# A change to a kernel

A Trainium2 kernel in raw Bass. Each change is traced through the code before it is run; then its result is given, and at the end why.

## The inputs

From the reference program:

~~~python
kernel_name = 'mk_vit_tower_cls_d1_tok_img1024_r4_9b7a0b'
~~~

The reference program's inputs, by name, type and shape:

~~~text
x: float32 [32, 3, 96, 96]
cls_tok: float32 [1, 1, 256]
L0_tok_W: float32 [768, 256]
L0_tok_b: float32 [256]
L0_tok_cls_token: float32 [1, 1, 256]
L0_tok_pos_embedding: float32 [1, 37, 256]
L0_tok_gamma: float32 [256]
L0_tok_beta: float32 [256]
L0_attn_W_in: float32 [256, 256]
L0_attn_W_k: float32 [256, 256]
L0_attn_W_v: float32 [256, 256]
L0_attn_W_q: float32 [256, 256]
L0_attn_W_beta: float32 [256, 256]
L0_attn_b_beta: float32 [8, 32]
L0_attn_W_out: float32 [256, 256]
L0_ffn_wq: float32 [256, 256]
L0_ffn_wk: float32 [256, 256]
L0_ffn_wv: float32 [256, 256]
L0_ffn_wo: float32 [256, 256]
L0_ffn_w_router: float32 [256, 8]
L0_ffn_wg: float32 [8, 256, 704]
L0_ffn_wu: float32 [8, 256, 704]
L0_ffn_wd: float32 [8, 704, 256]
L0_ffn_g1: float32 [256]
L0_ffn_g2: float32 [256]
~~~

## The kernel

This version passes the check below. Parts that the changes do not touch are left out, as marked.

~~~python
from contextlib import ExitStack
import concourse.bass as bass
from concourse import mybir
from concourse.alu_op_type import AluOpType as ALU
ACT = mybir.ActivationFunctionType
AX = mybir.AxisListType
F32 = mybir.dt.float32
BF16 = mybir.dt.bfloat16
ds = bass.ds
P = 128
IMAGES = 32
PATCHES = 36
T = PATCHES + 2
E = 256
EC = E // P
DPATCH = 768
DC = DPATCH // P
PAIRS = IMAGES // 2
SLOT = 64
TOKENS = IMAGES * T
# ... lines 21 to 23 left out
CHUNK = B8 * T
HEADS, DH = 16, 16
HG = HEADS // EC
# ... lines 27 to 31 left out
EPS_LN = 1e-5
EPS_RMS = 1e-6
class Mem:
# ... lines 35 to 42 left out
    def sb(self, name, shape, dt=F32):
        return self.stack.enter_context(self.nc.sbuf_tensor(name, shape, dt))
    def sem(self, name):
        return self.nc.alloc_semaphore(f"{self.stage}_{name}")
def pair_columns(ap, p, n=1):
    return ap[:, :, ds(p * 2 * T, 2 * T * n)].rearrange("q c (i t) -> q c i t", t=T)
def tokens_stage(nc, d, ps, h_all, zT, ident):
    GROUP = 4
    GROUPS = PAIRS // GROUP
    with Mem(nc, "tokens") as m:
# ... lines 53 to 56 left out
        add = m.sb("tok_add", [P, E])
        n1, n2 = m.sb("tok_normed", [P, GROUP, E]), m.sb("tok_scaled", [P, GROUP, E])
        stats, stats2 = m.sb("tok_stats", [P, GROUP, 6]), m.sb("tok_stats2", [P, GROUP, 6])
        mv = m.sb("tok_mv", [P, 2, GROUP, 2])
        ve, sd, rs = m.sb("tok_ve", [P, 2, GROUP]), m.sb("tok_sd", [P, 2, GROUP]), m.sb("tok_rs", [P, 2, GROUP])
        z = m.sb("tok_z", [P, GROUP, E])
        w_in, tab_in = m.sem("w_in"), m.sem("tab_in")
        x_in = [m.sem(f"x_in{s}") for s in range(GROUP)]
        add_ready, proj_done, h_ready, stats_ready, mv_ready = (m.sem(n) for n in (
            "add_ready", "proj_done", "h_ready", "stats_ready", "mv_ready"))
        ve_ready, sd_ready, rs_ready = m.sem("ve_ready"), m.sem("sd_ready"), m.sem("rs_ready")
# ... lines 68 to 85 left out
        def _(pe):
# ... lines 87 to 94 left out
            def turn(g, first):
                for s in range(GROUP):
                    pe.wait_ge(z_ready, GROUP * g + s + 1)
                    if not first:
                        pe.wait_ge(zt_out, GROUP * g + (s + 1 - GROUP))
                    for c in range(EC):
                        mm = pe.transpose(ps[:, GROUP + s, c * P:(c + 1) * P], z[:, s, c * P:(c + 1) * P], ident[:])
                    mm.then_inc(zt_done, 1)
# ... lines 103 to 112 left out
        def _(dve):
# ... lines 114 to 116 left out
            def alone(sem, value):
                dve.wait_ge(add_ready, 1)
                dve.wait_ge(sem, value)
# ... lines 120 to 158 left out
        def _(act):
# ... lines 160 to 163 left out
            def copy_out(g):
                for s in range(GROUP):
                    act.wait_ge(zt_done, GROUP * g + s + 1)
                    src = ps[:, GROUP + s, 0:E].rearrange("q (c i t) -> q c i t", c=EC, i=2)
                    for c in range(EC):
                        cp = act.activation(pair_columns(zT, GROUP * g + s)[:, c], src[:, c, :, 0:T], ACT.Copy)
# ... lines 170 to 175 left out
def projections_stage(nc, d, ps, zT, kn, qn, v_rows):
    TILES = -(-TOKENS // P)
    NV = 2 * E
    with Mem(nc, "projections") as m:
# ... lines 180 to 199 left out
        cells = [(n, c) for n in range(B4) for c in range(EC)]
        def cols(n):
# ... lines 202 to 226 left out
        def _(pe):
            pe.wait_ge(wts_in, 96)
            def product(w, src, bank, n, c):
                for k in range(EC):
                    mm = pe.matmul(ps[:, bank, 0:CHUNK], w[:, k, c * P:(c + 1) * P], src[:, k, cols(n)],
                                   start=(k == 0), stop=(k == EC - 1))
                return mm
# ... lines 234 to 298 left out
        def _(dve):
# ... lines 300 to 305 left out
            dve.wait_ge(n_ready, len(cells))
            dve.tensor_scalar(nrm[:], nrm[:], 1e-6, None, ALU.add).then_inc(e_ready, 1)
            dve.wait_ge(e_ready, 1)
            dve.reciprocal(nrm[:], nrm[:]).then_inc(r_ready, 1)
            dve.wait_ge(r_ready, 1)
            dve.wait_ge(kc_ready, len(cells))
            dve.tensor_tensor(kT[:], kT[:], nrm[:], ALU.mult).then_inc(k_ready, 1)
            for i in range(TILES):
# ... lines 314 to 318 left out
                dve.tensor_tensor(vb[0:rows, s, E:], ps[0:rows, s, E:], bb[0:rows], ALU.add).then_inc(bx_ready, 1)
                dve.tensor_copy(vb[0:rows, s, 0:E], ps[0:rows, s, 0:E]).then_inc(v_ready, 1)
                dve.wait_ge(bt_ready, i + 1)
                dve.tensor_scalar(vb[0:rows, s, E:], vb[0:rows, s, E:], 0.5, 0.5, ALU.mult, ALU.add).then_inc(b_ready, 1)
                dve.wait_ge(p0_ready, i + 1)
                dve.tensor_tensor(rest[0:rows, s], vb[0:rows, s], parts[0:rows, s, 0], ALU.subtract).then_inc(r1_ready, 1)
# ... lines 325 to 327 left out
def scan_stage(nc, d, ps, kn, qn, v_rows, o_rows):
    HALF = B8 // 2
    N = HALF * E
    LAST = T - 1
    with Mem(nc, "scan") as m:
        S = [m.sb(f"state{a}", [P, N]) for a in range(2)]
# ... lines 334 to 342 left out
        p_ready, r_done, u_ready, a_ready, s_ready, q_ready, o_done, t_ready = (
            [m.sem(f"{n}{a}") for a in range(2)] for n in (
                "p_ready", "r_done", "u_ready", "a_ready", "s_ready", "q_ready", "o_done", "t_ready"))
        beta_done, beta_ready, v1_done, o_out = (m.sem(n) for n in ("beta_done", "beta_ready", "v1_done", "o_out"))
        row_in, stored = ([m.sem(f"{n}{s}") for s in range(2)] for n in ("row_in", "stored"))
        zeroed, row_zeroed, const_in = m.sem("zeroed"), m.sem("row_zeroed"), m.sem("const_in")
# ... lines 349 to 356 left out
        def cycles(eng, cycle, first=4, last=LAST + 1):
# ... lines 358 to 365 left out
        def _(sp):
            for t, src in ((sel, "part_rows_to_block"), (neg, "minus_block_ones"), (osel, "block_sum_to_row")):
                sp.dma_start(t[:], d[src]).then_inc(const_in, 16)
            rows = v_rows.rearrange("(g b t) (a n) -> a g b t n", g=B4, t=T, a=PARTS)
            def load(t, s):
                for a in range(PARTS):
                    sp.dma_start(vrow[B4 * a:B4 * a + B4, s].rearrange("q b k m -> q b (k m)"),
                                 rows[a][:, :, ds(t, 1), :].rearrange("g b t n -> g b (t n)")).then_inc(row_in[s], 16)
# ... lines 374 to 388 left out
            for s in range(2):
                sp.wait_ge(stored[s], 16 * 4 * (T // 2))
        @block.gpsimd
        def _(pool):
            def cycle(c, s, i=None):
                for a in range(2):
                    pool.wait_ge(beta_ready, 2 * c + 1 + a)
                    if i is None and c == 0:
                        pool.wait_ge(zeroed, 2)
                    else:
                        pool.wait_ge(s_ready[a], c)
                    pool.tensor_tensor(Tb[a][:], bsb[a][:], S[a][:], ALU.mult).then_inc(t_ready[a], 1)
            cycles(pool, cycle, last=LAST)
        @block.scalar
        def _(act):
            def beta_copy(a, c, first):
# ... lines 405 to 407 left out
                act.activation(bsb[a][:], ps[:, 4:6, :].rearrange("q n x -> q (n x)"), ACT.Copy).then_inc(beta_ready, 1)
            def tanh(a, n):
                act.wait_ge(a_ready[a], n)
                act.activation(S[a][:], Tb[a][:], ACT.Tanh).then_inc(s_ready[a], 1)
# ... lines 412 to 429 left out
        def _(dve):
            for s in range(2):
                ms = dve.memset(vrow[:, s].rearrange("q b k m -> q (b k m)"), 0.0)
            ms.then_inc(row_zeroed, 1)
            for a in range(2):
                dve.memset(S[a][:], 0.0).then_inc(zeroed, 1)
            dve.wait_ge(zeroed, 2)
            def s_kn(a, c, first):
                if not first:
                    dve.wait_ge(s_ready[a], c)
                dve.tensor_tensor(st(Pb[a][:]), st(S[a][:]), vec(kn, c, a), ALU.mult).then_inc(p_ready[a], 1)
            def s_q(a, t, first):
# ... lines 442 to 444 left out
                dve.tensor_tensor(st(Qb[a][:]), st(S[a][:]), vec(qn, t, a), ALU.mult).then_inc(q_ready[a], 1)
            def update(a, t):
                dve.wait_ge(r_done[a], t + 1)
                dve.tensor_tensor(D(a), D(a), vec(kn, t, a), ALU.mult).then_inc(u_ready[a], 1)
                dve.wait_ge(u_ready[a], t + 1)
                dve.wait_ge(t_ready[a], t + 1)
                dve.tensor_tensor(Tb[a][:], ps[:, 2 * a:2 * a + 2, :].rearrange("q n x -> q (n x)"), Tb[a][:],
                                  ALU.add).then_inc(a_ready[a], 1)
            def cycle(c, s, i=None):
                front, back = i is not None or c <= LAST, i is not None or c >= 1
# ... lines 455 to 466 left out
        def _(pe):
# ... lines 468 to 484 left out
            def cycle(c, s, i=None):
                front, back = i is not None or c <= LAST, i is not None or c >= 1
# ... lines 487 to 491 left out
                if back:
                    pe.wait_ge(q_ready[0], c)
# ... lines 494 to 496 left out
                if front:
                    if back:
                        pe.wait_ge(a_ready[1], c)
                    rows(0, 1, s, 2, True).then_inc(v1_done, 1)
                if i is not None or c < LAST:
                    passes = (c + 1) // 2 if i is None else i + s
                    pe.wait_ge(row_in[1 - s], 48 * passes + 48)
                    pe.wait_ge(a_ready[0], c + 1)
# ... lines 505 to 507 left out
                if front:
                    pe.wait_ge(p_ready[1], c + 1)
                    sums(1)
                if back:
                    pe.wait_ge(q_ready[1], c)
                    outs(1, 1 - s)
            pe.wait_ge(row_in[0], 48)
            rows(1, 0, 0, 4, False).then_inc(beta_done, 1)
            rows(0, 0, 0, 0, True)
            cycles(pe, cycle)
def row(ap, p):
    return ap[:, ds(p, 1), :].rearrange("q a e -> q (a e)")
def ring(eng, step, count=PAIRS):
    for s in range(2):
        step(s, s, True)
    with eng.Fori(1, count // 2) as i:
# ... lines 524 to 563 stand in the diff
                         zero[:].rearrange("q (a e) -> q a e", a=1).broadcast_to([P, TILES, E])).then_inc(emptied, 16)
# ... lines 565 to 680 stand in the diff
        block = m.stack.enter_context(nc.Block())
        @block.sync
        def _(sp):
            for k, src in enumerate(("wq", "wk", "wq_perm", "wk_perm")):
                sp.dma_start(w[:, k], d[src]).then_inc(w_in, 16)
            sp.dma_start(cos[:], d["cos"]).then_inc(w_in, 16)
            sp.dma_start(sin[:], d["sin"]).then_inc(w_in, 16)
        @block.tensor
        def _(pe):
            pe.wait_ge(w_in, 96)
            for j, (n, c) in enumerate(cells):
                if j >= 2:
# ... lines 693 to 714 stand in the diff
            for j, (n, c) in enumerate(cells):
                for k, dst in enumerate((qr, kr)):
                    pool.wait_ge(t1_ready, 2 * j + k + 1)
                    pool.wait_ge(t2_ready, 2 * j + k + 1)
                    pool.tensor_tensor(dst[:, c, n * NW:(n + 1) * NW], t1[:, j % 2, k], t2[:, j % 2, k], ALU.add
                                       ).then_inc(r_ready, 1)
            pool.wait_ge(r_ready, 2 * len(cells))
def attention_stage(nc, d, ps, xnT, qr, kr, h_all, xh_all, ss, ident):
    W = HG * T
    with Mem(nc, "attention") as m:
        wv, wo = m.sb("wv", [P, EC, E]), m.sb("wo", [P, EC, E])
        causal = m.sb("causal", [P, T])
        hmask = m.sb("head_mask", [P, HG])
        q = m.sb("q_pair", [P, 2, EC, P])
        x = m.sb("xn_pair", [P, 2, EC, 2, 2, SLOT])
        km = m.sb("k_masked", [P, 2, EC, 2, HG, T])
        v2 = m.sb("v_blocks", [P, 2, 2, HEADS // 2, 2, DH])
        sc = m.sb("scores", [P, 2, HEADS, T])
        pr = m.sb("probs", [P, 2, HEADS, SLOT])
        pt = m.sb("probs_t", [P, 2, HEADS // 2, P])
        mx, sm, ri = m.sb("max", [P, 2, HEADS]), m.sb("sum", [P, 2, HEADS]), m.sb("inv_sum", [P, 2, HEADS])
# ... lines 736 to 741 stand in the diff
            "c_in", "zeroed", "x_ready", "q_ready", "k_ready", "v_done", "v_out", "s_done", "sc_ready", "mx_ready",
            "sub_ready", "p_ready", "sum_ready", "ri_ready", "pt_done", "pt_out", "pv_done", "at_ready", "at_done",
            "at_out", "wo_done", "hh_ready", "r_ready", "ss_ready"))
        block = m.stack.enter_context(nc.Block())
        PT, SC, VB, PV, AT, WO = 0, 2, 4, 5, 6, 7
        def cycles(eng, cycle):
            for c in range(4):
                cycle(c, c % 2, False)
            with eng.Fori(2, PAIRS // 2) as i:
                for s in range(2):
                    cycle(2 * i + s, s, True)
            cycle(PAIRS, 0, False)
            cycle(PAIRS + 1, 1, False)
        def has(c, loop, lag):
            return loop or 0 <= c - lag < PAIRS
        @block.sync
        def _(sp):
            for t, src in ((wv, "wv"), (wo, "wo"), (causal, "causal"), (hmask, "head_mask")):
# ... lines 760 to 779 stand in the diff
                mul.then_inc(k_ready, 1)
            ring(pool, prepare)
        @block.tensor
        def _(pe):
            pe.wait_ge(c_in, 64)
            def cycle(c, s, loop):
                if has(c, loop, 2):
                    pe.wait_ge(at_ready, c - 1)
                    if loop or c > 2:
                        pe.wait_ge(at_out, c - 2)
                    for e in range(EC):
                        mm = pe.transpose(ps[:, AT, e * P:(e + 1) * P], at[:, s, e * P:(e + 1) * P], ident[:])
                    mm.then_inc(at_done, 1)
# ... lines 793 to 800 left out
                if has(c, loop, 0):
# ... lines 802 to 809 left out
                    pe.wait_ge(q_ready, c + 1)
# ... lines 811 to 838 left out
        def _(act):
            def cycle(c, s, loop):
                if has(c, loop, 2):
# ... lines 842 to 844 left out
                    act.activation(atT[:, s], ps[:, AT, 0:E], ACT.Copy).then_inc(at_out, 1)
                if has(c, loop, 1):
                    act.wait_ge(pt_done, c)
                    act.activation(pt[:, 1 - s].rearrange("q h k -> q (h k)"),
                                   ps[:, PT:PT + 2, :].rearrange("q n x -> q (n x)"), ACT.Copy).then_inc(pt_out, 1)
                if has(c, loop, 0):
# ... lines 851 to 853 left out
                    else:
                        act.wait_ge(zeroed, 2)
                    for k in range(2):
                        rows = slice(SLOT * k, SLOT * k + SLOT)
                        src = ps[rows, VB, :].rearrange("q (i h a e) -> q i h a e", i=2, a=2, e=DH)
                        cp = act.activation(v2[rows, s, :, :, k, :], src[:, :, :, k, :], ACT.Copy)
                    cp.then_inc(v_out, 1)
# ... lines 861 to 864 left out
                    act.activation(pr[:, s, :, 0:T], sc[:, s], ACT.Exp, scale=float(DH) ** -0.5).then_inc(p_ready, 1)
                if has(c, loop, 2):
                    act.wait_ge(hh_ready, c - 1)
                    if loop or c > 2:
                        act.wait_ge(ss_ready, c - 2)
                    act.activation(junk[:], row(xh_all, c - 2), ACT.Square, accum_out=ss[:, ds(c - 2, 1)]
                                   ).then_inc(ss_ready, 1)
            cycles(act, cycle)
            act.wait_ge(ss_ready, PAIRS)
        @block.vector
        def _(dve):
            dve.memset(v2[:].rearrange("q s i h a e -> q (s i h a e)"), 0.0).then_inc(zeroed, 1)
            dve.memset(pr[:].rearrange("q s h k -> q (s h k)"), 0.0).then_inc(zeroed, 1)
# ... lines 878 to 880 left out
            def cycle(c, s, loop):
                if has(c, loop, 1):
# ... lines 883 to 885 left out
                    dve.tensor_reduce(sm[:, 1 - s], pr[:, 1 - s, :, 0:T], AX.X, ALU.add).then_inc(sum_ready, 1)
                    dve.wait_ge(sum_ready, c)
                    dve.reciprocal(ri[:, 1 - s], sm[:, 1 - s]).then_inc(ri_ready, 1)
                if has(c, loop, 0):
# ... lines 890 to 893 left out
                    for e in range(EC):
                        add = dve.tensor_tensor(sc[:, s, HG * e:HG * e + HG],
                                                ps[:, SC + e, 0:W].rearrange("q (h t) -> q h t", t=T), mask, ALU.add)
                    add.then_inc(sc_ready, 1)
# ... lines 898 to 900 left out
                    dve.tensor_tensor(sc[:, s], sc[:, s], per_head(mx, s, T), ALU.subtract).then_inc(sub_ready, 1)
                if has(c, loop, 1):
# ... lines 903 to 906 left out
                    dve.tensor_tensor(at[:, 1 - s].rearrange("q (h e) -> q h e", e=DH),
                                      ps[:, PV, 0:E].rearrange("q (h e) -> q h e", e=DH),
                                      per_head(ri, 1 - s, DH), ALU.mult).then_inc(at_ready, 1)
                if has(c, loop, 2):
                    p = c - 2
                    dve.wait_ge(wo_done, c - 1)
                    dve.tensor_tensor(row(xh_all, p), ps[:, WO, 0:E], row(xh_all, p), ALU.add).then_inc(hh_ready, 1)
                    dve.wait_ge(hh_ready, c - 1)
                    dve.tensor_tensor(row(h_all, p), row(xh_all, p), row(h_all, p), ALU.add).then_inc(r_ready, 1)
            cycles(dve, cycle)
            dve.wait_ge(r_ready, PAIRS)
def router_stage(nc, d, ps, h_all, xh_all, ss, wg, wu, w_in, slot_hi, slot_lo, w_hi, w_lo, tile_expert, x_slots, ident):
    with Mem(nc, "router") as m:
        wr = m.sb("w_router", [P, EC, EXPERTS])
        g2 = m.sb("g2_rows", [P, E])
        ms, rm, rr = (m.sb(n, [P, PAIRS]) for n in ("hh_ms", "hh_rms", "hh_rrms"))
# ... lines 923 to 930 left out
        before, allones = m.sb("rows_before", [P, P]), m.sb("all_ones", [P, P])
        valid, off = m.sb("valid_rows", [P, 1]), m.sb("off_slots", [P, 1])
        starts, index = m.sb("tile_starts", [P, TOKENS // P + 1]), m.sb("tile_index", [P, TILES])
        cnt, end, first = (m.sb(n, [P, EXPERTS]) for n in ("tiles_of", "tile_end", "first_slot"))
# ... lines 935 to 938 left out
        (c_in, ms_ready, rm_ready, rr_ready, xs_ready, xf_ready, xt_done, xt_out, l_done, l_ready, chain, e_ready,
         top_ready, left_ready, chosen_ready, rank_done, slots_ready, scattered) = (m.sem(n) for n in (
# ... lines 941 to 945 left out
        def _(sp):
            for t, src in ((wr, "w_router"), (g2, "g2_rows"), (before, "rows_before"), (allones, "all_ones"),
                           (valid, "valid_rows"), (off, "off_slots"), (starts, "tile_starts"), (index, "tile_index")):
                sp.dma_start(t[:], d[src]).then_inc(c_in, 16)
            for e in range(EXPERTS):
                for t, src in ((wg, "wg"), (wu, "wu")):
                    sp.dma_start(t[:, e], d[src][e]).then_inc(w_in, 16)
# ... lines 953 to 962 left out
        def _(pe):
            pe.wait_ge(c_in, 128)
            def turn(p, s, first):
                pe.wait_ge(xf_ready, p + 1)
                if not first:
                    pe.wait_ge(xt_out, p - 1)
                for c in range(EC):
                    mm = pe.transpose(ps[:, s, c * P:(c + 1) * P], xf[:, s, c * P:(c + 1) * P], ident[:])
                mm.then_inc(xt_done, 1)
                pe.wait_ge(xt_out, p + 1)
                if not first:
                    pe.wait_ge(l_ready, p - 1)
                for c in range(EC):
                    mm = pe.matmul(ps[:, 2 + s, 0:EXPERTS], xp[:, s, c, :], wr[:, c, :], start=(c == 0), stop=(c == EC - 1))
                mm.then_inc(l_done, 1)
# ... lines 978 to 983 left out
        def _(act):
            act.wait_ge(ms_ready, 1)
            act.activation(rm[:], ms[:], ACT.Sqrt).then_inc(rm_ready, 1)
            def out(p, s, first):
                act.wait_ge(xt_done, p + 1)
                if not first:
                    act.wait_ge(l_done, p - 1)
                act.activation(xp[:, s].rearrange("q c n -> q (c n)"), ps[:, s, 0:E], ACT.Copy).then_inc(xt_out, 1)
# ... lines 992 to 995 left out
        def _(dve):
# ... lines 997 to 1007 left out
            def scaled(p, s, first):
                if not first:
                    dve.wait_ge(xt_done, p - 1)
                dve.scalar_tensor_tensor(out=xf[:, s], in0=row(xh_all, p), scalar=rr[:, ds(p, 1)], in1=g2[:],
                                         op0=ALU.mult, op1=ALU.mult).then_inc(xf_ready, 1)
# ... lines 1013 to 1093 left out
def experts_stage(nc, d, ps, wg, wu, wd, w_in, tile_expert, x_slots, y_slots, ident):
# ... lines 1095 to 1097 left out
    G, U, HT, XT, Y = 0, 2, 4, 6, 7
    with Mem(nc, "experts") as m:
        x = m.sb("x_tile", [P, 2, E])
        xT = m.sb("xT_tile", [P, 2, E])
        g, h = m.sb("gate", [P, 2, HID]), m.sb("hidden", [P, 2, HID])
        hT = m.sb("hiddenT", [P, 2, FULL + 1, P])
        y = m.sb("y_tile", [P, 2, E])
        (xt_done, xt_out, gu_done, g_ready, h_ready, ht_done, ht_out, y_done, y_ready) = (m.sem(n) for n in (
            "xt_done", "xt_out", "gu_done", "g_ready", "h_ready", "ht_done", "ht_out", "y_done", "y_ready"))
        x_in, y_out = ([m.sem(f"{n}{s}") for s in range(2)] for n in ("x_in", "y_out"))
# ... lines 1108 to 1119 left out
        def _(sp):
            for s in range(2):
                sp.dma_start(x[:, s], tile(x_slots, s)).then_inc(x_in[s], 16)
            def cycle(c, s, loop):
                if loop or c + 2 < TILES:
                    sp.wait_ge(xt_done, c + 1)
# ... lines 1126 to 1133 left out
        def _(pe):
            def turn_x(t, s, n):
# ... lines 1136 to 1138 left out
                mm.then_inc(xt_done, 1)
            def expert(t):
                return pe.value_load(tile_expert[0:1, ds(t, 1)], min_val=0, max_val=EXPERTS - 1)
            def cycle(c, s, loop):
                if loop or 1 <= c:
                    pe.wait_ge(h_ready, 2 * c)
# ... lines 1145 to 1151 left out
                if loop or c < TILES:
                    e = expert(c)
                    pe.wait_ge(xt_out, c + 1)
# ... lines 1155 to 1163 left out
                if loop or 1 <= c:
# ... lines 1165 to 1173 left out
                    mm.then_inc(y_done, 1)
            pe.wait_ge(w_in, 16 * (2 * EXPERTS + 1))
# ... lines 1176 to 1186 left out
        def _(act):
            def x_copy(t, s, first):
                act.wait_ge(xt_done, t + 1)
                if not first:
                    act.wait_ge(gu_done, 2 * t - 2)
                act.activation(xT[:, s], ps[:, XT, 0:E], ACT.Copy).then_inc(xt_out, 1)
            def cycle(c, s, loop):
                if loop or 1 <= c:
                    act.wait_ge(ht_done, c)
                    if loop or c >= 3:
                        act.wait_ge(y_done, c - 2)
                    act.activation(hT[:, 1 - s, 0:FULL].rearrange("q j n -> q (j n)"),
                                   ps[:, HT:HT + 2, :].rearrange("q n x -> q (n x)")[:, 0:FULL * P], ACT.Copy)
                    act.activation(hT[0:TAIL, 1 - s, FULL], ps[0:TAIL, HT + FULL // 4, (FULL % 4) * P:(FULL % 4 + 1) * P],
                                   ACT.Copy).then_inc(ht_out, 1)
                if loop or c < TILES:
                    for k in range(2):
                        act.wait_ge(gu_done, 2 * c + k + 1)
                        if loop or c >= 2:
                            act.wait_ge(h_ready, 2 * c + k - 3)
# ... lines 1207 to 1213 left out
        def _(dve):
            def cycle(c, s, loop):
                if loop or c < TILES:
                    for k in range(2):
# ... lines 1218 to 1220 left out
                        dve.tensor_tensor(h[:, s, k * HALF:(k + 1) * HALF], ps[:, U + k, 0:HALF],
                                          g[:, s, k * HALF:(k + 1) * HALF], ALU.mult).then_inc(h_ready, 1)
                if loop or 1 <= c:
                    dve.wait_ge(y_done, c)
                    if loop or c >= 3:
                        y_stored(c, s, loop)
                    dve.tensor_copy(y[:, 1 - s], ps[:, Y, 0:E]).then_inc(y_ready, 1)
# ... lines 1228 to 1244 left out
def combine_stage(nc, h_all, slot_hi, slot_lo, w_hi, w_lo, y_slots, out):
    RING = 4
    GROUP = 4
    with Mem(nc, "combine") as m:
        y = m.sb("y_rows", [P, 2, RING, E])
        zeroed, added = m.sem("zeroed"), [m.sem("added_hi"), m.sem("added_lo")]
        y_in = [m.sem(f"y_in{s}") for s in range(RING)]
        stored = m.sem("out_stored")
        block = m.stack.enter_context(nc.Block())
        @block.gpsimd
        def _(pool):
            pool.wait_ge(zeroed, 1)
# ... lines 1257 to 1264 left out
        def _(dve):
            dve.memset(y[:].rearrange("q k s e -> q (k s e)"), 0.0).then_inc(zeroed, 1)
            for p in range(PAIRS):
                dve.wait_ge(y_in[p % RING], 32 * (p // RING) + 32)
                for k, w in enumerate((w_hi, w_lo)):
                    if k:
                        dve.wait_ge(added[0], p + 1)
                    dve.scalar_tensor_tensor(out=h_all[:, p], in0=y[:, k, p % RING], scalar=w[:, p:p + 1],
                                             in1=h_all[:, p], op0=ALU.mult, op1=ALU.add).then_inc(added[k], 1)
# ... lines 1274 to 1282 left out
def build(nc, d, out):
    v_rows = nc.dram_tensor("v_rows", (TOKENS, PARTS * 2 * E), BF16).ap()
    o_rows = nc.dram_tensor("o_rows", (IMAGES, T, E), F32).ap()
    x_slots = nc.dram_tensor("x_slots", (TILES * P, E), F32).ap()
    y_slots = nc.dram_tensor("y_slots", (TILES * P, E), F32).ap()
    with nc.psum_tensor("ps", [P, 8, 512], F32) as ps, Mem(nc) as m:
        ident = m.sb("ident", [P, P])
        h_all = m.sb("h_all", [P, PAIRS, E])
        w_in = m.sem("expert_w_in")
        with nc.cleanup_on_exit(), Mem(nc) as cell:
            kn = cell.sb("kn", [P, NH_CELL, CHUNK])
            qn = cell.sb("qn", [P, NH_CELL, CHUNK])
            with Mem(nc) as early:
                zT = early.sb("zT", [P, EC, TOKENS])
                tokens_stage(nc, d, ps, h_all, zT, ident)
                projections_stage(nc, d, ps, zT, kn, qn, v_rows)
            scan_stage(nc, d, ps, kn, qn, v_rows, o_rows)
        xh_all = m.sb("xh_all", [P, PAIRS, E])
# ... lines 1301 to 1307 stand in the diff
        wg, wu = (m.sb(n, [P, EXPERTS, EC, HID]) for n in ("expert_wg", "expert_wu"))
        slot_hi, slot_lo = (m.sb(n, [P, PAIRS], mybir.dt.int32) for n in ("slot_hi", "slot_lo"))
        w_hi, w_lo = m.sb("w_hi", [P, PAIRS]), m.sb("w_lo", [P, PAIRS])
        tile_expert = m.sb("tile_expert", [P, TILES], mybir.dt.int32)
        router_stage(nc, d, ps, h_all, xh_all, ss, wg, wu, w_in, slot_hi, slot_lo, w_hi, w_lo, tile_expert, x_slots,
                     ident)
        experts_stage(nc, d, ps, wg, wu, wd, w_in, tile_expert, x_slots, y_slots, ident)
        combine_stage(nc, h_all, slot_hi, slot_lo, w_hi, w_lo, y_slots, out)
def host_layout(np, bf16, inp):
    f = {k: np.ascontiguousarray(v) for k, v in inp.items()}
    a = {}
    def chunked(w):
        k = w.shape[0] // P
        return np.ascontiguousarray(w.reshape(k, P, w.shape[1]).transpose(1, 0, 2))
    x = f["x"].reshape(IMAGES, 3, 6, 16, 6, 16).transpose(0, 1, 3, 5, 2, 4).reshape(IMAGES, DC, P, PATCHES)
    xT = np.zeros((PAIRS, P, DC, 2, SLOT), np.float32)
    xT[..., 2:T] = x.reshape(PAIRS, 2, DC, P, PATCHES).transpose(0, 3, 2, 1, 4)
# ... lines 1325 to 1345 left out
    a["g1"] = np.ascontiguousarray(f["L0_ffn_g1"].reshape(EC, P).T)
    a["w_router"] = chunked(f["L0_ffn_w_router"])
    a["g2_rows"] = np.ascontiguousarray(np.broadcast_to(f["L0_ffn_g2"].reshape(1, E), (P, E)))
    a["wg"], a["wu"] = (np.stack([chunked(w) for w in f[f"L0_ffn_{n}"]]) for n in ("wg", "wu"))
    wd = np.zeros((EXPERTS, -(-HID // P) * P, E), np.float32)
    wd[:, :HID] = f["L0_ffn_wd"]
    a["wd"] = np.ascontiguousarray(np.stack([chunked(w) for w in wd]).transpose(1, 0, 2, 3))
    p = np.arange(P)
    a["ident"] = np.eye(P, dtype=np.float32)
    block = p // NCELL
    a["block_ones"] = (block[:, None] == block[None]).astype(np.float32)
    a["minus_block_ones"] = -a["block_ones"]
    osel = np.zeros((P, 4, P), np.float32)
    for k in range(4):
        osel[p, k, B4 * k + block] = 1.0
    a["block_sum_to_row"] = osel
    rows = (p[:, None] < PARTS * B4) & (p[:, None] % B4 == block[None])
    a["part_rows_to_block"] = rows.astype(bf16)
# ... lines 1364 to 1373 stand in the diff
    a["valid_rows"] = valid.astype(np.float32)[:, None]
    a["off_slots"] = np.where(valid, 0.0, TILES * P + 1.0 + p).astype(np.float32)[:, None]
    a["rows_before"] = (p[:, None] < p[None]).astype(np.float32)
    a["all_ones"] = np.ones((P, P), np.float32)
    a["tile_starts"] = np.ascontiguousarray(np.broadcast_to(P * np.arange(TOKENS // P + 1, dtype=np.float32),
                                                            (P, TOKENS // P + 1)))
    a["tile_index"] = np.ascontiguousarray(np.broadcast_to(np.arange(TILES, dtype=np.float32), (P, TILES)))
    a["head_mask"] = (p[:, None] // DH == np.arange(HG)[None]).astype(np.float32)
    return a
def kernel(**inputs):
    import ml_dtypes
    import numpy as np
    import concourse.bacc as bacc
    from concourse.bass_utils import run_bass_kernel_spmd
    nc = bacc.Bacc("TRN2", target_bir_lowering=False, num_devices=1)
    arrays = host_layout(np, ml_dtypes.bfloat16, inputs)
# ... lines 1390 to 1395 left out
~~~

## The check

Each version is built for the chip and then run in the instruction-level simulator with its race detector on. The run must end, and the outputs must be finite and agree with the reference within bounds. A version can fail by a data race, a semaphore race, a deadlock, NaN or inf, wrong values, a read of memory that it has not written, or a refusal by the build. The simulator fills memory that was never written with NaN and refuses most reads of bytes that still belong to an earlier tile.

## Change 1, to the kernel above

~~~diff
--- before.py
+++ after.py
@@ -524,40 +524,48 @@
         for s in range(2):
             step(2 * i + s, s, False)
 def cell_output_stage(nc, d, ps, o_pad, h_all, xh_all, xnT, ident, wd, w_late, x_slots):
+    GROUP = 4
+    GROUPS = PAIRS // GROUP
+    CT, Y, XT = 0, 2, 6
     with Mem(nc, "cell_output") as m:
         wo = m.sb("w_out_t", [P, EC, E])
         g1 = m.sb("g1_cols", [P, EC])
-        o = m.sb("o_tile", [P, 2, E])
-        th, a = m.sb("o_tanh", [P, 2, E]), m.sb("o_gate", [P, 2, E])
-        cell = m.sb("cell", [P, 2, E])
-        cellT = m.sb("cellT", [P, 2, E])
-        stats = m.sb("h1_stats", [P, PAIRS, 6])
-        mv = m.sb("h1_mv", [P, PAIRS, 2])
-        ve, sd, rs = m.sb("h1_ve", [P, PAIRS]), m.sb("h1_sd", [P, PAIRS]), m.sb("h1_rs", [P, PAIRS])
-        ss, ms, rm, rr = (m.sb(n, [P, PAIRS]) for n in ("xh_ss", "xh_ms", "xh_rms", "xh_rrms"))
-        junk = m.sb("xh_squares", [P, E])
+        o = m.sb("o_tile", [P, GROUP, E])
+        th, a = m.sb("o_tanh", [P, GROUP, E]), m.sb("o_gate", [P, GROUP, E])
+        cell = m.sb("cell", [P, GROUP, E])
+        cellT = m.sb("cellT", [P, GROUP, E])
+        stats, mv = m.sb("h1_stats", [P, GROUP, 6]), m.sb("h1_mv", [P, GROUP, 2])
+        ve, sd, rs, vr, ms, rm, rr = (m.sb(n, [P, GROUP]) for n in (
+            "h1_ve", "h1_sd", "h1_rs", "h1_vr", "xh_ms", "xh_rms", "xh_rrms"))
+        xn = m.sb("xn", [P, GROUP, E])
         zero = m.sb("empty_slot", [P, E])
-        zero_ready, emptied = m.sem("zero_ready"), m.sem("emptied")
-        xn = m.sb("xn", [P, 2, E])
-        (w_in, zeroed, th_ready, a_ready, c_ready, ct_done, ct_out, y_done, h_ready, st_ready, mv_ready, ve_ready,
-         sd_ready, rs_ready, xh_ready, ss_ready, ms_ready, rm_ready, rr_ready, xn_ready, xt_done, xt_out) = (
-            m.sem(n) for n in ("w_in", "zeroed", "th_ready", "a_ready", "c_ready", "ct_done", "ct_out", "y_done",
-                               "h_ready", "st_ready", "mv_ready", "ve_ready", "sd_ready", "rs_ready", "xh_ready",
-                               "ss_ready", "ms_ready", "rm_ready", "rr_ready", "xn_ready", "xt_done", "xt_out"))
-        o_in = [m.sem("o_in0"), m.sem("o_in1")]
+        (w_in, zeroed, zero_ready, emptied, th_ready, a_ready, c_ready, ct_done, ct_out, y_done, h_ready, st_ready,
+         mv_ready, ve_ready, sd_ready, rs_ready, xh_ready, vr_ready, ms_ready, rm_ready, rr_ready, xn_ready, xt_done,
+         xt_out) = (
+            m.sem(n) for n in (
+                "w_in", "zeroed", "zero_ready", "emptied", "th_ready", "a_ready", "c_ready", "ct_done", "ct_out",
+                "y_done", "h_ready", "st_ready", "mv_ready", "ve_ready", "sd_ready", "rs_ready", "xh_ready",
+                "vr_ready", "ms_ready", "rm_ready", "rr_ready", "xn_ready", "xt_done", "xt_out"))
+        o_in = [m.sem(f"o_in{s}") for s in range(GROUP)]
         block = m.stack.enter_context(nc.Block())
+        def half_bank(bank, s):
+            return ps[:, bank + s // 2, (s % 2) * E:(s % 2 + 1) * E]
         @block.sync
         def _(sp):
+            sp.wait_ge(zeroed, 1)
+            def load(g, first):
+                for s in range(GROUP):
+                    if not first:
+                        sp.wait_ge(c_ready, GROUP * g + (s + 1 - GROUP))
+                    for k in range(2):
+                        sp.dma_start(o[SLOT * k:SLOT * k + T, s],
+                                     o_pad[ds(2 * GROUP * g + 2 * s + k, 1)].rearrange("a t m -> (a t) m")
+                                     ).then_inc(o_in[s], 16)
+            load(0, True)
             sp.dma_start(wo[:], d["W_out"]).then_inc(w_in, 16)
             sp.dma_start(g1[:], d["g1"]).then_inc(w_in, 16)
-            sp.wait_ge(zeroed, 1)
-            def load(p, s, first):
-                if not first:
-                    sp.wait_ge(c_ready, p - 1)
-                for k in range(2):
-                    sp.dma_start(o[SLOT * k:SLOT * k + T, s], o_pad[ds(2 * p + k, 1)].rearrange("a t m -> (a t) m")
-                                 ).then_inc(o_in[s], 16)
-            ring(sp, load)
+            with sp.Fori(1, GROUPS) as g:
+                load(g, False)
             sp.dma_start(wd[:], d["wd"]).then_inc(w_late, 16)
             sp.wait_ge(zero_ready, 1)
             sp.dma_start(x_slots.rearrange("(n q) e -> q n e", q=P),
@@ -565,116 +573,147 @@
             sp.wait_ge(emptied, 16)
         @block.scalar
         def _(act):
-            def gate(p, s, first):
-                act.wait_ge(o_in[s], 32 * (p // 2) + 32 if first else 16 * (p - s) + 32)
-                if not first:
-                    act.wait_ge(a_ready, p - 1)
-                act.activation(th[:, s], o[:, s], ACT.Tanh, scale=0.5).then_inc(th_ready, 1)
-                act.wait_ge(ct_done, p + 1)
-                if not first:
-                    act.wait_ge(y_done, p - 1)
-                act.activation(cellT[:, s], ps[:, s, 0:E], ACT.Copy).then_inc(ct_out, 1)
-            ring(act, gate)
-            act.wait_ge(ve_ready, 1)
-            act.activation(sd[:], ve[:], ACT.Sqrt).then_inc(sd_ready, 1)
-            def squares(p):
-                act.wait_ge(xh_ready, p + 1)
-                act.activation(junk[:], row(xh_all, p), ACT.Square, accum_out=ss[:, ds(p, 1)]).then_inc(ss_ready, 1)
-            squares(0)
-            with act.Fori(1, PAIRS) as p:
-                act.wait_ge(ss_ready, p)
-                squares(p)
-            act.wait_ge(ms_ready, 1)
-            act.activation(rm[:], ms[:], ACT.Sqrt).then_inc(rm_ready, 1)
-            with act.Fori(0, PAIRS // 2) as i:
-                for s in range(2):
-                    act.wait_ge(xt_done, 2 * i + s + 1)
+            def tanh(g, first):
+                for s in range(GROUP):
+                    act.wait_ge(o_in[s], 32 * g + 32)
+                    if not first:
+                        act.wait_ge(a_ready, GROUP * g + (s + 1 - GROUP))
+                    act.activation(th[:, s], o[:, s], ACT.Tanh, scale=0.5).then_inc(th_ready, 1)
+            def copy_cell(g, first):
+                for s in range(GROUP):
+                    act.wait_ge(ct_done, GROUP * g + s + 1)
+                    if not first:
+                        act.wait_ge(y_done, GROUP * g + (s + 1 - GROUP))
+                    act.activation(cellT[:, s], half_bank(CT, s), ACT.Copy).then_inc(ct_out, 1)
+            def copy_xn(g):
+                for s in range(GROUP):
+                    act.wait_ge(xt_done, GROUP * g + s + 1)
+                    src = half_bank(XT, s).rearrange("q (c i t) -> q c i t", c=EC, i=2)
                     for c in range(EC):
-                        cp = act.activation(xnT[:, c, ds((2 * i + s) * P, P)], ps[:, 4 + s, c * P:(c + 1) * P],
-                                            ACT.Copy, scale=g1[:, c:c + 1])
+                        cp = act.activation(pair_columns(xnT, GROUP * g + s)[:, c], src[:, c, :, 0:T], ACT.Copy,
+                                            scale=g1[:, c:c + 1])
                     cp.then_inc(xt_out, 1)
+            def roots(g):
+                act.wait_ge(ve_ready, g + 1)
+                act.activation(sd[:], ve[:], ACT.Sqrt).then_inc(sd_ready, 1)
+                act.wait_ge(ms_ready, g + 1)
+                act.activation(rm[:], ms[:], ACT.Sqrt).then_inc(rm_ready, 1)
+            act.wait_ge(w_in, 32)
+            tanh(0, True)
+            tanh(1, False)
+            copy_cell(0, True)
+            roots(0)
+            with act.Fori(1, GROUPS - 1) as g:
+                tanh(g + 1, False)
+                copy_cell(g, False)
+                copy_xn(g - 1)
+                roots(g)
+            copy_cell(GROUPS - 1, False)
+            copy_xn(GROUPS - 2)
+            roots(GROUPS - 1)
+            copy_xn(GROUPS - 1)
         @block.tensor
         def _(pe):
+            def turn(g, first):
+                for s in range(GROUP):
+                    pe.wait_ge(c_ready, GROUP * g + s + 1)
+                    if not first:
+                        pe.wait_ge(ct_out, GROUP * g + (s + 1 - GROUP))
+                    for c in range(EC):
+                        mm = pe.transpose(half_bank(CT, s)[:, c * P:(c + 1) * P], cell[:, s, c * P:(c + 1) * P], ident[:])
+                    mm.then_inc(ct_done, 1)
+            def product(g, first):
+                for s in range(GROUP):
+                    pe.wait_ge(ct_out, GROUP * g + s + 1)
+                    if not first:
+                        pe.wait_ge(h_ready, GROUP * g + (s + 1 - GROUP))
+                    for c in range(EC):
+                        mm = pe.matmul(ps[:, Y + s, 0:E], cellT[:, s, c * P:(c + 1) * P], wo[:, c, :],
+                                       start=(c == 0), stop=(c == EC - 1))
+                    mm.then_inc(y_done, 1)
+            def turn_xn(g, first):
+                for s in range(GROUP):
+                    pe.wait_ge(xn_ready, GROUP * g + s + 1)
+                    if not first:
+                        pe.wait_ge(xt_out, GROUP * g + (s + 1 - GROUP))
+                    for c in range(EC):
+                        mm = pe.transpose(half_bank(XT, s)[:, c * P:(c + 1) * P], xn[:, s, c * P:(c + 1) * P], ident[:])
+                    mm.then_inc(xt_done, 1)
             pe.wait_ge(w_in, 32)
-            def turn(p, s, first):
-                pe.wait_ge(c_ready, p + 1)
-                if not first:
-                    pe.wait_ge(ct_out, p - 1)
-                for c in range(EC):
-                    mm = pe.transpose(ps[:, s, c * P:(c + 1) * P], cell[:, s, c * P:(c + 1) * P], ident[:])
-                mm.then_inc(ct_done, 1)
-                pe.wait_ge(ct_out, p + 1)
-                if not first:
-                    pe.wait_ge(h_ready, p - 1)
-                for c in range(EC):
-                    mm = pe.matmul(ps[:, 2 + s, 0:E], cellT[:, s, c * P:(c + 1) * P], wo[:, c, :],
-                                   start=(c == 0), stop=(c == EC - 1))
-                mm.then_inc(y_done, 1)
-            ring(pe, turn)
-            def turn_xn(p, s, first):
-                pe.wait_ge(xn_ready, p + 1)
-                if not first:
-                    pe.wait_ge(xt_out, p - 1)
-                for c in range(EC):
-                    mm = pe.transpose(ps[:, 4 + s, c * P:(c + 1) * P], xn[:, s, c * P:(c + 1) * P], ident[:])
-                mm.then_inc(xt_done, 1)
-            ring(pe, turn_xn)
+            turn(0, True)
+            product(0, True)
+            turn(1, False)
+            product(1, False)
+            turn_xn(0, True)
+            with pe.Fori(2, GROUPS) as g:
+                turn(g, False)
+                product(g, False)
+                turn_xn(g - 1, False)
+            turn_xn(GROUPS - 1, False)
         @block.vector
         def _(dve):
             dve.memset(o[:].rearrange("q a e -> q (a e)"), 0.0).then_inc(zeroed, 1)
             dve.memset(zero[:], 0.0).then_inc(zero_ready, 1)
-            def front(p, s, first):
-                dve.wait_ge(th_ready, p + 1)
-                dve.scalar_tensor_tensor(out=a[:, s], in0=th[:, s], scalar=1.0, in1=o[:, s], op0=ALU.add, op1=ALU.mult
-                                         ).then_inc(a_ready, 1)
-                dve.wait_ge(a_ready, p + 1)
-                if not first:
-                    dve.wait_ge(ct_done, p - 1)
-                dve.scalar_tensor_tensor(out=cell[:, s], in0=a[:, s], scalar=0.5, in1=o[:, s], op0=ALU.mult,
-                                         op1=ALU.mult).then_inc(c_ready, 1)
-            def back(p, s):
-                dve.wait_ge(y_done, p + 1)
-                dve.tensor_tensor(row(h_all, p), ps[:, 2 + s, 0:E], row(h_all, p), ALU.add).then_inc(h_ready, 1)
-                dve.wait_ge(h_ready, p + 1)
-                dve.bn_stats(row(stats, p), row(h_all, p)).then_inc(st_ready, 1)
-            front(0, 0, True)
-            front(1, 1, True)
-            back(0, 0)
-            with dve.Fori(1, PAIRS // 2) as i:
-                front(2 * i, 0, False)
-                back(2 * i - 1, 1)
-                front(2 * i + 1, 1, False)
-                back(2 * i, 0)
-            back(PAIRS - 1, 1)
-            dve.wait_ge(st_ready, PAIRS)
-            for p in range(PAIRS):
-                dve.bn_aggr(mv[:, p], stats[:, p]).then_inc(mv_ready, 1)
-            dve.wait_ge(mv_ready, PAIRS)
-            dve.tensor_scalar(ve[:], mv[:, :, 1], EPS_LN, None, ALU.add).then_inc(ve_ready, 1)
-            dve.wait_ge(sd_ready, 1)
-            dve.reciprocal(rs[:], sd[:]).then_inc(rs_ready, 1)
-            dve.wait_ge(rs_ready, 1)
-            with dve.Fori(0, PAIRS) as p:
-                dve.tensor_scalar(row(xh_all, p), row(h_all, p), mv[:, ds(p, 1), 0], rs[:, ds(p, 1)],
-                                  ALU.subtract, ALU.mult).then_inc(xh_ready, 1)
-            dve.wait_ge(ss_ready, PAIRS)
-            dve.tensor_scalar(ms[:], ss[:], 1.0 / E, EPS_RMS, ALU.mult, ALU.add).then_inc(ms_ready, 1)
-            dve.wait_ge(rm_ready, 1)
-            dve.reciprocal(rr[:], rm[:]).then_inc(rr_ready, 1)
-            dve.wait_ge(rr_ready, 1)
-            dve.wait_ge(xh_ready, PAIRS)
-            def scaled(p, s, first):
-                if not first:
-                    dve.wait_ge(xt_done, p - 1)
-                dve.tensor_scalar(xn[:, s], row(xh_all, p), rr[:, ds(p, 1)], None, ALU.mult).then_inc(xn_ready, 1)
-            ring(dve, scaled)
+            def alone(sem, value):
+                dve.wait_ge(zero_ready, 1)
+                dve.wait_ge(sem, value)
+            def front(g, first):
+                for s in range(GROUP):
+                    dve.wait_ge(th_ready, GROUP * g + s + 1)
+                    dve.scalar_tensor_tensor(out=a[:, s], in0=th[:, s], scalar=1.0, in1=o[:, s], op0=ALU.add,
+                                             op1=ALU.mult).then_inc(a_ready, 1)
+                for s in range(GROUP):
+                    dve.wait_ge(a_ready, GROUP * g + s + 1)
+                    if not first:
+                        dve.wait_ge(ct_done, GROUP * g + (s + 1 - GROUP))
+                    dve.scalar_tensor_tensor(out=cell[:, s], in0=a[:, s], scalar=0.5, in1=o[:, s], op0=ALU.mult,
+                                             op1=ALU.mult).then_inc(c_ready, 1)
+            def back(g, first):
+                for s in range(GROUP):
+                    dve.wait_ge(y_done, GROUP * g + s + 1)
+                    dve.tensor_tensor(row(h_all, GROUP * g + s), ps[:, Y + s, 0:E], row(h_all, GROUP * g + s), ALU.add
+                                      ).then_inc(h_ready, 1)
+                alone(h_ready, GROUP * g + GROUP)
+                for s in range(GROUP):
+                    dve.bn_stats(stats[:, s], row(h_all, GROUP * g + s)).then_inc(st_ready, 1)
+                alone(st_ready, GROUP * g + GROUP)
+                for s in range(GROUP):
+                    dve.bn_aggr(mv[:, s], stats[:, s]).then_inc(mv_ready, 1)
+                dve.wait_ge(mv_ready, GROUP * g + GROUP)
+                dve.tensor_scalar(ve[:], mv[:, :, 1], EPS_LN, None, ALU.add).then_inc(ve_ready, 1)
+                dve.wait_ge(sd_ready, g + 1)
+                dve.reciprocal(rs[:], sd[:]).then_inc(rs_ready, 1)
+                dve.wait_ge(rs_ready, g + 1)
+                dve.tensor_tensor(vr[:], mv[:, :, 1], rs[:], ALU.mult).then_inc(vr_ready, 1)
+                dve.wait_ge(vr_ready, 2 * g + 1)
+                dve.tensor_tensor(vr[:], vr[:], rs[:], ALU.mult).then_inc(vr_ready, 1)
+                dve.wait_ge(vr_ready, 2 * g + 2)
+                dve.tensor_scalar(ms[:], vr[:], EPS_RMS, None, ALU.add).then_inc(ms_ready, 1)
+                for s in range(GROUP):
+                    dve.tensor_scalar(row(xh_all, GROUP * g + s), row(h_all, GROUP * g + s), mv[:, s, 0:1],
+                                      rs[:, s:s + 1], ALU.subtract, ALU.mult).then_inc(xh_ready, 1)
+                dve.wait_ge(rm_ready, g + 1)
+                dve.reciprocal(rr[:], rm[:]).then_inc(rr_ready, 1)
+                dve.wait_ge(rr_ready, g + 1)
+                for s in range(GROUP):
+                    dve.wait_ge(xh_ready, GROUP * g + s + 1)
+                    if not first:
+                        dve.wait_ge(xt_done, GROUP * g + (s + 1 - GROUP))
+                    dve.tensor_scalar(xn[:, s], row(xh_all, GROUP * g + s), rr[:, s:s + 1], None, ALU.mult
+                                      ).then_inc(xn_ready, 1)
+            front(0, True)
+            front(1, False)
+            back(0, True)
+            with dve.Fori(1, GROUPS - 1) as g:
+                front(g + 1, False)
+                back(g, False)
+            back(GROUPS - 1, False)
 def rotary_stage(nc, d, ps, xnT, qr, kr):
-    NW = 512
-    SLOTS = PAIRS * P // NW
-    cells = [(n, c) for n in range(SLOTS) for c in range(EC)]
+    NW = CHUNK
+    cells = [(n, c) for n in range(TOKENS // NW) for c in range(EC)]
     with Mem(nc, "rotary") as m:
         w = m.sb("w_rope", [P, 4, EC, E])
-        cos, sin = m.sb("cos", [P, SLOT]), m.sb("sin", [P, SLOT])
+        cos, sin = m.sb("cos", [P, T]), m.sb("sin", [P, T])
         t1, t2 = m.sb("rope_cos", [P, 2, 2, NW]), m.sb("rope_sin", [P, 2, 2, NW])
         w_in, mm_done, t1_ready, t2_ready, r_ready = (m.sem(n) for n in (
             "w_in", "mm_done", "t1_ready", "t2_ready", "r_ready"))
@@ -693,22 +732,22 @@
                     pe.wait_ge(t2_ready, 2 * j - 2)
                 for k in range(4):
                     for e in range(EC):
-                        mm = pe.matmul(ps[:, 4 * (j % 2) + k, :], w[:, k, e, c * P:(c + 1) * P],
+                        mm = pe.matmul(ps[:, 4 * (j % 2) + k, 0:NW], w[:, k, e, c * P:(c + 1) * P],
                                        xnT[:, e, n * NW:(n + 1) * NW], start=(e == 0), stop=(e == EC - 1))
                 mm.then_inc(mm_done, 1)
         @block.vector
         def _(dve):
             dve.wait_ge(w_in, 96)
             def tab(t):
-                return t[:].rearrange("q (a t) -> q a t", a=1).broadcast_to([P, NW // SLOT, SLOT])
+                return t[:].rearrange("q (a t) -> q a t", a=1).broadcast_to([P, NW // T, T])
             for j, (n, c) in enumerate(cells):
                 dve.wait_ge(mm_done, j + 1)
                 if j >= 2:
                     dve.wait_ge(r_ready, 2 * j - 2)
                 for k in range(2):
                     for t, table, bank, ready in ((t1, cos, k, t1_ready), (t2, sin, 2 + k, t2_ready)):
-                        dve.tensor_tensor(t[:, j % 2, k].rearrange("q (a t) -> q a t", t=SLOT),
-                                          ps[:, 4 * (j % 2) + bank, :].rearrange("q (a t) -> q a t", t=SLOT),
+                        dve.tensor_tensor(t[:, j % 2, k].rearrange("q (a t) -> q a t", t=T),
+                                          ps[:, 4 * (j % 2) + bank, 0:NW].rearrange("q (a t) -> q a t", t=T),
                                           tab(table), ALU.mult).then_inc(ready, 1)
         @block.gpsimd
         def _(pool):
@@ -736,6 +775,7 @@
         at = m.sb("attn", [P, 2, E])
         atT = m.sb("attnT", [P, 2, E])
         junk = m.sb("hh_squares", [P, E])
+        emptied = m.sem("emptied")
         (c_in, zeroed, x_ready, q_ready, k_ready, v_done, v_out, s_done, sc_ready, mx_ready, sub_ready, p_ready,
          sum_ready, ri_ready, pt_done, pt_out, pv_done, at_ready, at_done, at_out, wo_done, hh_ready, r_ready,
          ss_ready) = (m.sem(n) for n in (
@@ -760,20 +800,22 @@
                 sp.dma_start(t[:], d[src]).then_inc(c_in, 16)
         @block.gpsimd
         def _(pool):
+            pool.memset(x[:].rearrange("q s c i k t -> q (s c i k t)"), 0.0).then_inc(emptied, 1)
+            pool.memset(q[:].rearrange("q s c n -> q (s c n)"), 0.0).then_inc(emptied, 1)
             pool.wait_ge(c_in, 64)
+            pool.wait_ge(emptied, 2)
             def prepare(p, s, first):
-                cols = ds(p * P, P)
                 if not first:
                     pool.wait_ge(v_done, p - 1)
                 for k in range(2):
-                    cp = pool.tensor_copy(x[:, s, :, :, k, :], xnT[:, :, cols].rearrange("q c (i t) -> q c i t", i=2))
+                    cp = pool.tensor_copy(x[:, s, :, :, k, 0:T], pair_columns(xnT, p))
                 cp.then_inc(x_ready, 1)
                 if not first:
                     pool.wait_ge(s_done, p - 1)
-                pool.tensor_copy(q[:, s], qr[:, :, cols]).then_inc(q_ready, 1)
+                pool.tensor_copy(q[:, s].rearrange("q c (i t) -> q c i t", i=2)[:, :, :, 0:T], pair_columns(qr, p)).then_inc(q_ready, 1)
                 for c in range(EC):
                     for k in range(2):
-                        keys = kr[:, c, ds(p * P + SLOT * k, T)].rearrange("q (a t) -> q a t", a=1)
+                        keys = kr[:, c, ds(2 * T * p + T * k, T)].rearrange("q (a t) -> q a t", a=1)
                         mask = hmask[:].rearrange("q (h a) -> q h a", a=1)
                         mul = pool.tensor_tensor(km[:, s, c, k], keys.broadcast_to([P, HG, T]),
                                                  mask.broadcast_to([P, HG, T]), ALU.mult)
@@ -1301,7 +1343,7 @@
         ss = m.sb("hh_ss", [P, PAIRS])
         wd = m.sb("expert_wd", [P, EXPERTS, HID // P + 1, E])
         with Mem(nc) as att:
-            xnT, qr, kr = (att.sb(n, [P, EC, PAIRS * P]) for n in ("xnT", "q_rot", "k_rot"))
+            xnT, qr, kr = (att.sb(n, [P, EC, TOKENS]) for n in ("xnT", "q_rot", "k_rot"))
             cell_output_stage(nc, d, ps, o_rows, h_all, xh_all, xnT, ident, wd, w_in, x_slots)
             rotary_stage(nc, d, ps, xnT, qr, kr)
             attention_stage(nc, d, ps, xnT, qr, kr, h_all, xh_all, ss, ident)
@@ -1364,10 +1406,8 @@
     freq = 1.0 / 10000.0 ** (np.arange(0, DH, 2, dtype=np.float32) / DH)
     ang = np.einsum("i,j->ij", np.arange(T, dtype=np.float32), freq)
     ang = np.concatenate([ang, ang], -1)[:, p % DH].T
-    cos, sin = np.zeros((P, SLOT), np.float32), np.zeros((P, SLOT), np.float32)
-    cos[:, :T] = np.cos(ang)
-    sin[:, :T] = np.sin(ang) * np.where(p % DH < DH // 2, -1.0, 1.0)[:, None]
-    a["cos"], a["sin"] = cos.astype(np.float32), sin.astype(np.float32)
+    sign = np.where(p % DH < DH // 2, -1.0, 1.0)[:, None]
+    a["cos"], a["sin"] = np.cos(ang).astype(np.float32), (np.sin(ang) * sign).astype(np.float32)
     t = p % SLOT
     a["causal"] = np.where(np.arange(T)[None] > t[:, None], -1e30, 0.0).astype(np.float32)
     valid = p % SLOT < T
~~~

### Trace

1. Hunks in order.
- `cell_output_stage` set-up: `GROUP = 4`, `GROUPS = 4`, `CT, Y, XT = 0, 2, 6`. Buffers grow from 2 to 4 slots, statistics become per group, `o_in` gets 4 semaphores, and `half_bank` is added.
- SP: `load(g, first)` per group.
- ACT: `tanh`, `copy_cell`, `copy_xn`, `roots`. The `Square` pass is gone.
- PE: `turn`, `product`, `turn_xn`, interleaved by group.
- DVE: `front`, `back`, `vr`/`ms` in place of `ss`.
- `rotary_stage`: `NW = CHUNK`, tables `[P, T]`.
- `attention_stage`: `emptied`, two Pool memsets, packed column indices.
- `build`: `xnT, qr, kr` become `[P, EC, TOKENS]`.
- `host_layout`: unpadded `cos`, `sin`.

2. Load and gate. Trip g=1, s=0: SP waits `c_ready` >= 4+1-4 = 1, then two DMAs raise `o_in[0]` to 64. ACT waits 32*1+32 = 64 and `a_ready` >= 1. The last trip, g=3, s=3, waits `c_ready` >= 12 and `o_in[3]` >= 128. The image index is 8g+2s+k, at most 31. The pad rows of `o` come from the DVE memset, through `zeroed`, SP, `o_in`. May `a[:, s]` be overwritten while the previous `cell` operation reads it? Its `th_ready` needs the new load, which needs `c_ready` of that slot; closed by `sp.wait_ge(c_ready, GROUP * g + (s + 1 - GROUP))`.

3. Does the interleave deadlock? ACT: tanh(0), tanh(1), copy_cell(0), roots(0). DVE: front(0), front(1), back(0). PE: turn(0), product(0), turn(1), product(1), turn_xn(0). front(1) needs `ct_done` 1..4, given by turn(0). product(0) needs `ct_out` 4, from copy_cell(0), whose preceding tanh(1) needs only `a_ready` 1..4 and the loads. back(0) gets `y_done` 4 and raises `ve_ready`, and `roots(0)` answers.
Middle trip g=1: tanh(2) needs `c_ready` 5..8 through SP, already given by front(1). copy_cell(1) needs `ct_done` 8 and `y_done` 4. product(1) needs `h_ready` 4 and `ct_out` 8. turn_xn(0) then feeds copy_xn(0). roots(1) waits for back(1), which needs `y_done` 8.
End: copy_cell(3), copy_xn(2), roots(3), copy_xn(3) meet product(3), turn_xn(2), turn_xn(3). No cycle.

4. Statistics. `vr` becomes var*rs, then var*rs*rs, and `ms` adds `EPS_RMS`. With mean-centred `xh` that is its mean square, so the deleted `Square` sum is replaced exactly in mathematics. `vr_ready` waits are 2g+1 and 2g+2, with two increments a group. Can `rr` be rewritten while the previous group's `xn` operations read it? `rm_ready` g+1 follows copy_xn(g-1) on ACT, which waits `xt_done` 4g, which follows `xn_ready` 4g. Closed. `mv` and `rs` are held by the `xh_ready` waits; `stats` by `mv_ready`; `ve` and `sd` by `sd_ready` and `rs_ready`.

5. PSUM bytes in this stage. `Y + s` uses banks 2 to 5, one per slot, each guarded by `h_ready`. `half_bank(CT, s)` puts s=0 and s=1 in bank 0, columns 0:256 and 256:512, and s=2, 3 in bank 1. `half_bank(XT, s)` does the same with banks 6 and 7. Overwriting of the same bytes is guarded by `ct_out` and `xt_out`. No accumulation happens in these banks, so flag clearing over a bank does no harm.

6. Is an access by PE to one half ordered against ACT reading the other half? The Trainium skill's PSUM page says that a TensorE write and a ScalarE read of one bank and quadrant at the same time raise a collision even at disjoint columns, and that guarding goes by bank, not address.
Across groups: turn(g+1) follows product(g), which waits `ct_out` 4g+4, so all copies of group g are over. Closed for CT across groups.
Within a group: ACT copies s=0 after `act.wait_ge(ct_done, GROUP * g + s + 1)`, that is 4g+1, and PE writes s=1 in the same bank after `pe.wait_ge(c_ready, GROUP * g + s + 1)`, 4g+2. For `first` or later trips, PE's other wait for s=1 is on the previous group's `ct_out`. Nothing orders the s=1 transposes against the s=0 copy. In practice tanh(g+1) and its load delay ACT, so CT may rarely overlap in time.

7. The same question for XT, last group. After `roots(3)`, ACT goes straight to copy_xn(3) and waits `xt_done` >= 13. DVE issues the reciprocal, then `xn` for s=0, 1, 2, 3 with only `xt_done` waits of 9..12, already met. PE transposes s=0 into bank 6 columns 0:256, `xt_done` = 13, and ACT starts two copies reading all 128 partitions of bank 6. PE's next wait is `xn_ready` >= 14 and `xt_out` >= 10. `xt_out` 10 is met by copy_xn(2). So the s=1 transposes write bank 6, columns 256:512, as soon as DVE finishes the second 256-element operation. By the ScalarE page's timing, two 76-element ACTIVATEs with a pointer scale take several hundred ns, about the spacing of DVE operations. The accesses are unordered and also likely to overlap. Followed to a failure: a bank conflict.

8. Across XT groups: turn_xn(g) s=0 waits `xt_out` 4g-3, which frees only slot 0, while the copy of slot 1 may still read bank 6. On PE, product(g) comes before turn_xn(g-1), and its `ct_out` comes from copy_cell(g), which on ACT precedes copy_xn(g-1) but follows copy_xn(g-2). So the preceding group is done for the looped trips. For turn_xn(3), no such product intervenes; its `xn_ready` 13 needs roots(3), after copy_xn(2) was issued. Closed except within the group.

9. Transposed copy to `xnT`: `half_bank(XT, s)` is 256 = c2*i2*64, `src[:, c, :, 0:T]` is [P, 2, 38], and `pair_columns(xnT, p)[:, c]` is [P, 2, 38]. Shapes match; the last pair ends at column 16*76 = 1216.

10. Rotary: the factor `B8` is in left-out lines; the 38-column `tab` divides `CHUNK = B8 * T` for any value, and `CHUNK` already fits a bank in `product` of the projections. The table shapes are [128, 38] on both sides. Whole coverage needs `CHUNK` to divide `TOKENS`, which B8 = 8 would give.

11. Attention: both memsets are waited by `pool.wait_ge(emptied, 2)` before the copies, and pads of `x` and `q` stay zero in both slots. `kr` is indexed at 76p+38k, the packed layout. Pool touches SBUF only. Pad query rows get finite scores. Closed. SBUF falls in `att` by 19.5 KiB against 12 KiB of added slots, so space is fine.

12. Weighing. Counts, values and buffers hold. The fault met is the shared bank: the `half_bank` read by ACT against PE's write of its neighbour, unordered in every group and overlapping in the last `copy_xn`. Only a checker that looks at bytes alone would let it through. The forecast is a data race by PSUM bank conflict.

Verdict before the run: it fails with a data race (chance of passing: 36 in 100).

### Result

The version failed with a data race.

~~~text
PsumBankConflict: PSUM bank conflict (core 0): Activation READ(ps) and the earlier PE WRITE(ps) both use PSUM bank 0, partitions 0-31, and nothing orders them: the earlier instruction is PE instruction #816 and engine Activation is only synchronized with PE instructions through #814.
Prior Instruction I-2286 :  PE Matmult out=[dt.float32@ps_set+384:[[4096, 128], [1, 128]]] in=[dt.float32@ident_set:[[128, 128], [1, 128]], dt.float32@cell_set+384:[[1024, 128], [1, 128]]] start_tensor_calc=True stop_tensor_calc=True is_transpose=True tile_size=(128, 128) tile_position=(0, 0)  update:S[cell_output_ct_done]++1
Current Instruction I-2082 : ACT Activation wait:S[cell_output_ct_done]>=1 out=[dt.float32@cellT_set:[[1024, 128], [1, 256]]] in=[dt.float32@ps_set:[[4096, 128], [1, 256]], 0, 1, 0] func=ActivationFunctionType.Copy  update:S[cell_output_ct_out]++1
~~~

## Trying a fix

Step 6 found this: nothing orders the ACT copy for `s=0`, released by `ct_done` >= 1, which reads bank 0, against PE #816, which writes `ps+384`, in the `s=1` half. A repair can count both halves before reading; step 7's XT pair needs a repair too, and its refill both copies.

~~~diff
--- before.py
+++ after.py
@@ -582,5 +582,5 @@
             def copy_cell(g, first):
                 for s in range(GROUP):
-                    act.wait_ge(ct_done, GROUP * g + s + 1)
+                    act.wait_ge(ct_done, GROUP * g + (s | 1) + 1)
                     if not first:
                         act.wait_ge(y_done, GROUP * g + (s + 1 - GROUP))
@@ -588,5 +588,5 @@
             def copy_xn(g):
                 for s in range(GROUP):
-                    act.wait_ge(xt_done, GROUP * g + s + 1)
+                    act.wait_ge(xt_done, GROUP * g + (s | 1) + 1)
                     src = half_bank(XT, s).rearrange("q (c i t) -> q c i t", c=EC, i=2)
                     for c in range(EC):
@@ -636,5 +636,5 @@
                     pe.wait_ge(xn_ready, GROUP * g + s + 1)
                     if not first:
-                        pe.wait_ge(xt_out, GROUP * g + (s + 1 - GROUP))
+                        pe.wait_ge(xt_out, GROUP * g + ((s | 1) + 1 - GROUP))
                     for c in range(EC):
                         mm = pe.transpose(half_bank(XT, s)[:, c * P:(c + 1) * P], xn[:, s, c * P:(c + 1) * P], ident[:])
~~~

ACT now reads a shared bank only after both PE halves are written, and `product` already waits for all CT copies before the next `turn`. For XT the refill waits for both copies. The later waits bring a deadlock risk, but PE issues all four slots without needing a copy of the same group, so none appears. What remains is a second fault hidden in the rotary or attention changes. Chance of passing: 86 in 100.

The patched version passed the check.

The run confirms that no conflict remains in the simulator; the patched version was not run on a chip. Waiting for both halves before either is read cures the fault, and gives up the overlap of PE filling an odd slot while ACT copies its even neighbour. The `xt_out` edit adds order that step 8 had already found in the program orders of ACT and PE and their other waits, so the refill did not need a wait for "both copies", as the text before the patch says; no run tested it, or the `xt_done` edit, alone.

## Why change 1 failed

Accesses by two engines to one PSUM bank and quadrant need an order even where their columns are disjoint. Before the change each slot had a whole bank, `ps[:, s, 0:E]`, so a slot's own waits were enough.

The PSUM page of the Trainium skill says that the chip raises `PSUM_COLLISION` when two such accesses coincide, mostly with wrong reads. For the reported pair, `tanh(1)` and its loads, which stand before that copy, probably keep them apart. The same flaw in `XT` likely overlaps; not run.

The trace in hindsight. The forecast was right, and step 6 decided it. One sentence there is false: "For `first` or later trips, PE's other wait for s=1 is on the previous group's `ct_out`". With `first` true, `if not first` skips it, so only `c_ready` is waited on. Its remark that `tanh(g+1)` and its load delay ACT does not hold for the last group either: no `tanh(4)` exists, and `copy_cell(3)` follows `roots(2)`. Step 7's overlap in `XT` is an estimate, not run, and step 12 states it as "overlapping". Its "only `xt_done` waits" is not exact: each `xn` operation also waits `xh_ready`, 13 to 16 in the last group, but those count DVE's own earlier operations and do not change the argument. Step 10 rested on the left-out `B8`. The passing run of the patched version, in the simulator, settles the doubts of steps 2 to 4 and 9 to 11 on deadlock, values, packed indices and space: of the lines they rest on, the `ct_done` and `xt_done` waits on ACT and the `xt_out` wait in `turn_xn` only became stricter, and the rest stay unchanged.

To carry over. When a change packs two slots into one PSUM bank, check every access to one slot against every access to the other by a different engine, reads and writes alike, by bank and partition quadrant; waits that guard each slot's own bytes do not by themselves order the neighbours.
